# A change to a kernel

A Trainium2 kernel in Tile. Each change is traced through the code before it is run; then its result is given, and at the end why.

## The inputs

From the reference program:

~~~python
kernel_name = 'mk_gps_d1_gnn_r16_cd2c35'
~~~

The reference program's inputs, by name, type and shape:

~~~text
x: float32 [625, 1024]
src: int32 [20000]
dst: int32 [20000]
L0_gnn_W_self0: float32 [1024, 1024]
L0_gnn_W_neigh0: float32 [1024, 1024]
L0_gnn_b0: float32 [1024]
L0_gnn_W_self1: float32 [1024, 1024]
L0_gnn_W_neigh1: float32 [1024, 1024]
L0_gnn_b1: float32 [1024]
L0_mix_Wq: float32 [1024, 1024]
L0_mix_Wk: float32 [1024, 1024]
L0_mix_Wv: float32 [1024, 1024]
L0_mix_Wo: float32 [1024, 1024]
L0_mix_bo: float32 [1024]
L0_ffn_router_w: float32 [1024, 8]
L0_ffn_w1: float32 [8, 1024, 1024]
L0_ffn_w2: float32 [8, 1024, 1024]
L0_ffn_shared_gate_up: float32 [1024, 2048]
L0_ffn_shared_down: float32 [1024, 1024]
L0_ffn_shared_gate_w: float32 [1024, 1]
~~~

## The kernel

This version passes the check below. Parts that the changes do not touch are left out, as marked.

~~~python
from contextlib import ExitStack
import concourse.bass as bass
import concourse.tile as tile
from concourse import mybir
from concourse.bass import ds
from concourse._compat import with_exitstack
from concourse.masks import make_identity
F32 = mybir.dt.float32
F32R = mybir.dt.float32r
F16 = mybir.dt.float16
BF16 = mybir.dt.bfloat16
I32 = mybir.dt.int32
U32 = mybir.dt.uint32
AF = mybir.ActivationFunctionType
ALU = mybir.AluOpType
AX = mybir.AxisListType
N = 625
T = 128
NT = -(-N // T)
NP = N + 1
D = 1024
KT = D // 128
XP = NT * T
E = 20000
NG = 10
ET = 125
CH = E // (ET * NG)
EP = E // (2 * ET)
WIN = 128
SPAN = NP + WIN
BITS = 5
HW = 313
RING = 40
NE = 8
CAPS = (224, 224, 224, 160, 160, 160, 128, 128)
WIDE = 6
REG = sum(CAPS)
OVB = 8
ROWS = REG + OVB * 128
SPARE = NT * T - N
ALL = ROWS + -(-2 * SPARE // 32) * 32
TURNED = [(half, 2 * g + u) for g in range(2) for half in range(2) for u in range(2)]
RANKS = (0, 1, 2, 6, 3, 4, 5, 7)
WARM = 34
MORE = 3
PARTS = ((0, 314), (314, 312))
SPARTS = ((0, 3 * T), (3 * T, NP - 3 * T))
LEAD = 30
EPS = 1e-5
MAGIC = 1.5 * 2.0 ** 23
def rows(t):
    return slice(0, min(T, N - t * T))
def cols(t):
    return slice(t * T, min((t + 1) * T, N))
def pieces(t):
    n = min(T, N - t * T)
    m = n // 16 * 16
    return [(slice(t * T + a, t * T + b), slice(a, b)) for a, b in ((0, m), (m, n)) if b > a]
@with_exitstack
def gps_layer(ctx: ExitStack, tc: tile.TileContext, x, src, dst,
# ... lines 61 to 63 left out
    const = ctx.enter_context(tc.tile_pool(name="const", bufs=1))
    big = ctx.enter_context(tc.tile_pool(name="big", bufs=6))
    wts = ctx.enter_context(tc.tile_pool(name="wts", bufs=3))
    tmp = ctx.enter_context(tc.tile_pool(name="tmp", bufs=5))
    small = ctx.enter_context(tc.tile_pool(name="small", bufs=4))
    psum = ctx.enter_context(tc.tile_pool(name="psum", bufs=8, space=bass.MemoryType.PSUM))
    dram = ctx.enter_context(tc.tile_pool(name="dram", bufs=1, space=bass.MemoryType.DRAM))
    def slot_t(name, dt=F32R):
        t = big.tile([128, KT, XP], dt, name=name, tag="big")
        return t
    def slot_n(name, dt=F32):
        t = big.tile([128, NT, D], dt, name=name, tag="big")
        return t
    def bank(name="ps"):
        return psum.tile([128, 512], F32, name=name, tag="ps")
    def split(srcap, hi, lo, eng=None, order=lambda ins: ins):
        return (order(nc.scalar.copy(hi, srcap)), order((eng or nc.vector).tensor_sub(lo, srcap, hi.bitcast(F32))))
    class Stream:
        def __init__(self, ahead, pair=None):
            self.pair, self.one, self.ready = pair, None, []
            self.todo, self.loaded, self.ahead, self.raw = [], 0, ahead, {}
            self.used = 0
            self.stop, self.more = None, None
        def add(self, ap):
            self.todo.append(ap)
        def load(self, upto):
            while self.loaded < min(upto, len(self.todo), self.stop or upto):
                ap = self.todo[self.loaded]
                if callable(ap):
                    ap = self.todo[self.loaded] = ap()
                if self.one is not None:
                    r = self.one
                elif self.more is not None and self.loaded % 2:
                    r = self.more.tile([128, D], F32, name="wmore", tag="wmore", bufs=MORE)
                else:
                    r = wts.tile([128, D], F32, name="wraw", tag="wraw")
                v = r.rearrange("p (a b) -> p a b", b=ap.shape[2])
                dma = nc.sync.dma_start(v, ap)
                if self.loaded < 3:
                    tc.keep_in_program_order(dma)
                self.raw[self.loaded] = r
                self.loaded += 1
        def next(self, eng=None, into=None, **order):
            if self.ready:
                return self.ready.pop(0)
            i = self.used
            self.used += 1
            self.load(max(i + self.ahead, i + 1))
            ap = self.todo[i]
            r = self.raw.pop(i)
            if into is not None:
                hi, lo = into
            elif self.pair is not None:
                hi, lo = self.pair[:, i % 2, 0, :], self.pair[:, i % 2, 1, :]
            else:
                hi = wts.tile([128, D], F32R, name="whi", tag="whi")
                lo = wts.tile([128, D], F32R, name="wlo", tag="wlo")
            split(r, hi, lo, eng, **order)
            b = ap.shape[2]
            return (hi.rearrange("p (a b) -> p a b", b=b), lo.rearrange("p (a b) -> p a b", b=b))
    st = Stream(3)
    def cols_ap(w, o):
        return w.rearrange("(k p) n -> p k n", p=128)[:, :, o * 128:(o + 1) * 128]
    def rows_ap(w, half, u):
        return w.rearrange("(k p) n -> p k n", p=128)[:, 2 * u:2 * u + 2, half * 512:(half + 1) * 512]
    def row_aps(w):
        return [rows_ap(w, half, u) for half in range(2) for u in range(4)]
    def pair_aps(w):
        v = w.rearrange("(k p) n -> p k n", p=128)
        return [v[:, 4 * g:4 * g + 4, q * 256:(q + 1) * 256] for q in range(4) for g in range(2)]
    def add_ws(w, base=0):
        for o in range(KT):
            st.add(cols_ap(w, base + o))
    def add_ts(w):
        for ap in row_aps(w):
            st.add(ap)
# ... lines 140 to 147 left out
    for o in range(KT):
        st.add(cols_ap(sgu, o))
        st.add(cols_ap(sgu, KT + o))
    def turned_aps(w):
        return [rows_ap(w, half, u) for half, u in TURNED]
    turns, turn_v = None, {}
    def ranked(w, aps, r, i):
        if r not in turn_v:
            turn_v[r] = nc.sync.value_load(turns[0:1, r:r + 1], min_val=0, max_val=NE - 1)
        return aps(w[ds(turn_v[r], 1)].rearrange("e k n -> (e k) n"))[i]
    for r in RANKS:
        for w, aps in ((w1, pair_aps), (w2, row_aps)) if r < WIDE else ((w1, row_aps), (w2, turned_aps)):
            for i in range(8):
                st.add(lambda w=w, aps=aps, r=r, i=i: ranked(w, aps, r, i))
    st.stop = len(st.todo)
    add_ts(sdown)
    def ts_half(xh, xl, accs, first=True, last=True, step=None):
# ... lines 165 to 177 left out
    def ws_tile(xh, xl, accs, parts, last=True, w=None, step=None):
        wh, wl = w or st.next()
        for kt in range(KT):
            for (c0, n), ps in zip(parts, accs):
                c = slice(c0, c0 + n)
                s = last and kt == KT - 1
                nc.tensor.matmul(ps[:, :n], wh[:, kt, :], xh[:, kt, c], start=kt == 0, stop=False)
                nc.tensor.matmul(ps[:, :n], wh[:, kt, :], xl[:, kt, c], start=False, stop=False)
                nc.tensor.matmul(ps[:, :n], wl[:, kt, :], xh[:, kt, c], start=False, stop=s)
            if step:
                step()
    at_ctx = ExitStack()
    atp = at_ctx.enter_context(tc.tile_pool(name="atp", bufs=1))
    edge_ctx = ExitStack()
    edgep = edge_ctx.enter_context(tc.tile_pool(name="edgep", bufs=1))
    warm = const.tile([1, 1], F32, name="warm")
    nc.vector.memset(warm, 1.0)
    nc.scalar.activation(warm, warm, AF.Sqrt)
    epst = const.tile([128, 1], F32, name="epst")
    nc.vector.memset(epst, EPS)
    ident = const.tile([128, 128], F32, name="ident")
    make_identity(nc, ident)
    iota = edgep.tile([128, HW], F16, name="iota")
    nc.gpsimd.iota(iota, pattern=[[1, HW]], base=0, channel_multiplier=0,
                   allow_small_or_imprecise_dtypes=True)
    cold = edgep.tile([128, 512], BF16, name="cold")
# ... lines 204 to 207 left out
    mid = edgep.tile([128, 1], F32, name="mid")
    nc.gpsimd.memset(mid, MAGIC)
    def stats(xt, mv, half=None, order=None):
        st6 = half if half is not None else small.tile([128, 2, 6], F32, name="bnst")
        for h in range(2):
            if half is None:
                order(nc.vector.bn_stats(st6[:mv.shape[0], h, :], xt[:, h * 512:(h + 1) * 512]))
        (order or (lambda ins: ins))(nc.vector.bn_aggr(mv, st6[:mv.shape[0]]))
    def inv_std(var, y, z, a, order=lambda ins: ins):
        order(nc.scalar.activation(y, var, AF.Sqrt, bias=epst[:y.shape[0]]))
        order(nc.vector.tensor_scalar(a, var, EPS, None, op0=ALU.add))
        order(nc.vector.reciprocal(y, y))
        order(nc.vector.tensor_mul(z, y, y))
        order(nc.vector.scalar_tensor_tensor(z, z, -0.5, a, op0=ALU.mult, op1=ALU.mult))
        order(nc.vector.scalar_tensor_tensor(y, z, 1.5, y, op0=ALU.add, op1=ALU.mult))
    def normalise(eng, yt, xt, mean, y, z):
        if eng is nc.vector:
            nc.vector.tensor_scalar(yt, xt, mean, y, op0=ALU.subtract, op1=ALU.mult)
        else:
            nc.vector.scalar_tensor_tensor(z, mean, -1.0, y, op0=ALU.mult, op1=ALU.mult)
            nc.scalar.activation(yt, xt, AF.Identity, bias=z, scale=y)
    def by_k(nat):
        return nat.rearrange("p (c k) -> p k c", k=KT)
    def to_t(nat, t, hi, lo, order=None, both={}):
        for g in range(2):
            ps = bank("pst").rearrange("p (a b) -> p a b", b=128)
            for k in range(4):
                kt = 4 * g + k
                tr = nc.tensor.transpose(ps[:, k, rows(t)], nat[:, kt], ident[rows(t), rows(t)])
                if order:
                    order(tr)
            done = split(ps[:, :, rows(t)], hi[:, 4 * g:4 * g + 4, cols(t)], lo[:, 4 * g:4 * g + 4, cols(t)],
                         **both)
        return done
    def pad(*tiles):
        for t in tiles:
            nc.vector.memset(t[:, :, N:NP].bitcast(F32), 0.0)
    def recip(dsttile, a, scratch):
        nc.vector.reciprocal(dsttile, a)
        nc.vector.scalar_tensor_tensor(scratch, dsttile, -1.0, a, op0=ALU.mult, op1=ALU.mult)
        nc.vector.tensor_scalar(scratch, scratch, 2.0, None, op0=ALU.add)
        nc.vector.tensor_mul(dsttile, dsttile, scratch)
    xnh, xnl = slot_t("xnh"), slot_t("xnl")
    pad(xnh, xnl)
    ei = edgep.tile([EP, 2, 2 * ET], I32, name="ei")
    xts = big.tile([128, NT, D], F32, name="xts", tag="big")
    keep = tc.keep_in_program_order
    def load_x(t):
        for r, p in pieces(t):
            keep(nc.sync.dma_start(xts[p, t, :], x[r, :]))
# ... lines 258 to 264 left out
    lnv = const.tile([128, NT, 2], F32, name="lnv")
    nc.vector.memset(lnv, 1.0)
    lnt = const.tile([128, 3, NT], F32, name="lnt")
    def first_stats(t):
        stats(xts[rows(t), t, :], lnv[rows(t), t, :], order=keep)
    def first_scale(a, b):
        inv_std(lnv[:T, a:b, 1], *(lnt[:T, i, a:b] for i in range(3)), order=keep)
        keep(nc.vector.scalar_tensor_tensor(lnt[:T, 1, a:b], lnv[:T, a:b, 0], -1.0, lnt[:T, 0, a:b],
                                            op0=ALU.mult, op1=ALU.mult))
    def first_norm(t, eng):
        p = rows(t)
        y, z = lnt[p, 0, t:t + 1], lnt[p, 1, t:t + 1]
        if eng is nc.vector:
            keep(nc.vector.tensor_scalar(xts[p, t, :], xts[p, t, :], y, z, op0=ALU.mult, op1=ALU.add))
        else:
            keep(nc.scalar.activation(xts[p, t, :], xts[p, t, :], AF.Identity, bias=z, scale=y))
    def first_turn(t):
        return to_t(xts[rows(t), t, :].rearrange("p (k c) -> p k c", c=128), t, xnh, xnl, keep, dict(order=keep))
    edges = edgep.tile([EP, 2, 2 * ET], F32, name="edges")
    edt = edgep.tile([128, 2, 2, NG, CH // 2], F32, name="edt")
    esrc, edst = edt[:ET, 0], edt[:ET, 1]
    first_dst = edgep.tile([128, NG], F32, name="first_dst")
    first_col = edgep.tile([1, NG], I32, name="first_col")
    def turn_edges():
        pse = bank("psed")[:, :4 * EP].rearrange("p (a b) -> p a b", b=EP)
        for i in range(4):
            nc.tensor.transpose(pse[:ET, i, :], edges[:, i // 2, (i % 2) * ET:(i % 2 + 1) * ET], ident[:EP, :EP])
        keep(nc.scalar.copy(edt[:ET].rearrange("p a h g j -> p (a h) (g j)"), pse[:ET]))
        psf = bank("psf")
        nc.tensor.transpose(psf[:, :EP], edges[:, 1, 0:1].to_broadcast([EP, 128]), ident[:EP, :EP])
        keep(nc.scalar.copy(first_dst, psf[:, :EP].rearrange("p (g j) -> p g j", g=NG)[:, :, 0]))
    kbuf = big.tile([128, 4, NP], F32, name="kbuf", tag="big")
    fourth = big.tile([128, 2, D], F32R, name="fourth", tag="big")
    ksum = const.tile([128, KT], F32, name="ksum")
    krs = const.tile([128, KT], F32, name="krs")
    kscr = const.tile([128, KT], F32, name="kscr")
    def keys_back(o):
        ke = kbuf[:, o % 4, :N]
        for t0, n in ((0, NT - 1), (NT - 1, 1)):
            ps = bank("pskt").rearrange("p (a b) -> p a b", b=128)
            p = rows(t0)
            for t in range(n):
                nc.tensor.transpose(ps[p, t, :], ke[:, cols(t0 + t)], ident)
            nc.scalar.copy(knat[p, t0:t0 + n, o * 128:(o + 1) * 128], ps[p, :n, :])
    def keys_exp(o):
        ke = kbuf[:, o % 4, :N]
        mx = small.tile([128, 2], F32, name="mx")
        nc.vector.reduce_max(mx[:, 0:1], ke, axis=AX.X)
        nc.vector.tensor_scalar(mx[:, 1:2], mx[:, 0:1], -1.0, None, op0=ALU.mult)
        nc.scalar.activation(ke, ke, AF.Exp, bias=mx[:, 1:2], accum_out=ksum[:, o:o + 1])
# ... lines 315 to 327 left out
        c, ps = slice(c0, c0 + n), kps[0]
# ... lines 329 to 340 left out
    def keys_steps(n):
        for _ in range(n):
            k = ks[0]
            ks[0] += 1
            if 10 <= k < 4 * KT + 10 and k % 4 == 2:
                keys_exp((k - 10) // 4)
            if 14 <= k < 4 * KT + 14 and k % 4 == 2:
                keys_back((k - 14) // 4)
            if k < 8 * KT:
                keys_step(k)
    def keys_weights(o):
        wks[o] = st.next(into=(fourth[:, 0, :], fourth[:, 1, :]) if o == 3 else None, order=keep)
# ... lines 353 to 382 left out
    field = edgep.tile([128, 2, NG, CH // 2], F32, name="field")
    srow = edgep.tile([128, 2, NG, CH // 2], F32, name="srow")
    unit = edgep.tile([128, 2, NG, CH // 2], I32, name="unit")
# ... lines 386 to 394 left out
    hot = big.tile([128, RING, 2 * WIN], F16, name="hot", tag="big")
    packed = edgep.tile([128, SPAN], F32, name="packed")
    nc.gpsimd.memset(packed, 0.0)
    def one_hot(h, i, g):
        e = (slice(0, ET), i // 8, g, slice(i % 8, i % 8 + 1))
        nc.vector.tensor_scalar(h[:ET, :WIN], iota[:ET, :WIN], edst[e], None, op0=ALU.is_equal)
        return nc.vector.tensor_scalar(h[:ET, WIN:], iota[:ET, :WIN], srow[e], unit[e].bitcast(F32),
                                       op0=ALU.is_equal, op1=ALU.mult)
    pa, made, counted, hots = [None], [0], [0], []
    def one_hots(n):
        for _ in range(n):
            c = made[0]
            if c < NG * CH:
                made[0] += 1
                hots.append(one_hot(hot[:, c % RING, :], c % CH, c // CH))
    def count_group():
        pa[0] = bank("pa")
        for i in range(CH):
            h = hot[:ET, counted[0] % RING, :]
            counted[0] += 1
            nc.tensor.matmul(pa[0][:, :WIN], h[:, WIN:], h[:, :WIN], start=i == 0, stop=i == CH - 1)
    def place_group():
        g = counted[0] // CH - 1
        with tc.issue_after(hots[-1].ins):
            first_v = nc.vector.value_load(first_col[0:1, g:g + 1], min_val=0, max_val=N - 1)
        to = packed[:T, ds(first_v, WIN)]
        nc.vector.tensor_add(to, to, pa[0][:T, :WIN])
    b0n = const.tile([KT, 128], F32, name="b0n")
    nc.gpsimd.dma_start(b0n, b0.rearrange("(k p) -> k p", p=128))
    b0t = const.tile([128, KT], F32, name="b0t")
# ... lines 425 to 445 left out
    ath = atp.tile([128, NT, XP], F32R, name="ath")
    degs = const.tile([128, 5, NT], F32, name="degs")
    nc.gpsimd.memset(degs, 0.0)
    ones = const.tile([128, 128], F32R, name="ones")
    nc.vector.memset(ones.bitcast(F32), 1.0)
    dinv = const.tile([128, NP], F32, name="dinv")
    def unpack():
        for s in range(NT - 1, 0, -1):
            step = 2.0 ** (BITS * (s - 2))
            part = tmp.tile([128, NP], F32, name="part", tag="tmp")
            nc.scalar.activation(part[:T], packed[:T, :NP], AF.Identity, bias=mid[:T], scale=1.0 / step)
            nc.vector.tensor_scalar(ath[:T, s, :NP], part[:T], MAGIC, None, op0=ALU.subtract)
            nc.vector.scalar_tensor_tensor(packed[:T, :NP], ath[:T, s, :NP].bitcast(F32), -step, packed[:T, :NP],
                                           op0=ALU.mult, op1=ALU.add)
        nc.scalar.activation(ath[:T, 0, :NP], packed[:T, :NP], AF.Identity, scale=2.0 ** (2 * BITS))
        nc.vector.reduce_max(degs[:T, 4, 1:2], ath[:T, NT - 1, :NP].bitcast(F32), axis=AX.X)
    def inverse_degrees():
        nc.vector.tensor_scalar(degs[:T, 1, :], degs[:T, 0, :], 1.0, None, op0=ALU.max)
        recip(degs[:T, 2, :], degs[:T, 1, :], degs[:T, 3, :])
    few = const.tile([1, 4], F32, name="few")
    def degrees():
        for i, (c0, n) in enumerate(PARTS):
            ps = bank("psdg")
            for s in range(NT):
                nc.tensor.matmul(ps[:, :n], ones[rows(s), :], ath[rows(s), s, c0:c0 + n], start=s == 0, stop=s == NT - 1)
            nc.vector.reduce_sum(few[:, i:i + 1], ps[:1, :n], axis=AX.X)
            deg = tmp.tile([128, 2, PARTS[0][1]], F32, name="deg", tag="tmp")
            nc.vector.tensor_scalar(deg[:, 0, :n], ps[:, :n], 1.0, None, op0=ALU.max)
            recip(dinv[:, c0:c0 + n], deg[:, 0, :n], deg[:, 1, :n])
    rare = const.tile([1, 1], I32, name="rare")
    def look():
        ps = bank("psdm")
        for t in range(NT):
            nc.tensor.transpose(ps[rows(t), t:t + 1], dinv[:1, cols(t)], ident[:1, :1])
        for a, b in ((0, NT - 1), (NT - 1, NT)):
            nc.vector.tensor_copy(degs[rows(a), 2, a:b], ps[rows(a), a:b])
        nc.tensor.transpose(ps[:1, 128:128 + T], degs[:T, 4, 1:2], ident[:T, :T])
        nc.vector.reduce_max(few[:, 2:3], ps[:1, 128:128 + T], axis=AX.X)
        nc.vector.tensor_add(few[:, 0:1], few[:, 0:1], few[:, 1:2])
        nc.vector.tensor_scalar(few[:, 0:1], few[:, 0:1], float(E), None, op0=ALU.is_lt)
        nc.vector.scalar_tensor_tensor(rare, few[:, 2:3], 16.0, few[:, 0:1], op0=ALU.is_ge, op1=ALU.add)
    ard = dram.tile([NT * WIN, NP], F32, name="ard")
    atd = dram.tile([N, NP], F32R, name="atd")
    def recount():
        acc = tmp.tile([128, NP], F32, name="acc", tag="tmp")
        sep = tmp.tile([128, 2, HW], F32, name="sep", tag="tmp")
        ct = tmp.tile([128, HW], F32, name="ct", tag="tmp")
# ... lines 493 to 496 left out
        with tc.For_i(0, NT, 1) as r:
            nc.vector.memset(acc, 0.0)
            with tc.For_i(0, NG, 1) as g:
                ps = bank("pa")
                for i in range(CH):
                    h = tmp.tile([128, WIN + HW + 1], F16, name="hrare", tag="tmp")
# ... lines 503 to 513 left out
        for j in range(NT):
            aj = tmp.tile([128, NP], F32, name="aj", tag="tmp")
            nc.gpsimd.dma_start(aj[rows(j)], ard[cols(j), :])
            for s in range(NT):
                ps = bank("psat")
                nc.tensor.transpose(ps[rows(s), rows(j)], aj[rows(j), cols(s)], ident[rows(j), rows(j)])
                al = tmp.tile([128, T], F32R, name="al", tag="tmp")
                split(ps[rows(s), rows(j)], ath[rows(s), s, cols(j)], al[rows(s), rows(j)])
                nc.gpsimd.dma_start(atd[cols(s), cols(j)], al[rows(s), rows(j)])
        for t in range(NT):
            pt = bank("psdt")
            for s in range(NT):
                al = tmp.tile([128, T], F32R, name="al", tag="tmp")
# ... lines 527 to 531 left out
    def low_part(s):
        al = tmp.tile([128, NP], F32R, name="al", tag="tmp")
        nc.gpsimd.dma_start(al[rows(s), :N], atd[cols(s), :N])
        nc.vector.memset(al[rows(s), N:NP].bitcast(F32), 0.0)
        return al
    def inverse(t0, n):
        ps = bank("psd").rearrange("p (a b) -> p a b", b=128)
        for t in range(n):
            p = rows(t0 + t)
            nc.tensor.transpose(ps[:, t, p], degs[p, 2, t0 + t:t0 + t + 1].to_broadcast([p.stop, 128]), ident[p, p])
        c = slice(t0 * T, min((t0 + n) * T, N))
        nc.scalar.copy(dinv[:, c], ps.rearrange("p a b -> p (a b)")[:, :c.stop - c.start])
    xsd = dram.tile([ALL, D], F32, name="xsd")
    ysd = dram.tile([ALL, D], F32, name="ysd")
    zt = const.tile([128, 256], F32, name="zt")
    zrows = [(xsd, r) for r in range(0, ROWS, 256)] + [(ysd, r) for r in range(REG, ROWS, 256)]
    zrows = [(buf, r, min(256, ROWS - r)) for buf, r in zrows]
    def fill():
        for i, (buf, r, n) in enumerate(zrows):
            if i:
                nc.gpsimd.memset(zt, 0.0)
            else:
                nc.gpsimd.tensor_scalar(zt, hself[:, 7, :256], 0.0, 0.0, op0=ALU.max, op1=ALU.min)
            nc.gpsimd.dma_start(buf[r:r + n, :].rearrange("(p a) (c d) -> p (a c) d", p=128, d=256),
                                zt[:, None, :].to_broadcast([128, n // 32, 256]))
        nc.gpsimd.dma_start(ysd[ROWS:, :].rearrange("p (c d) -> p c d", d=256),
                            zt[:ALL - ROWS, None, :].to_broadcast([ALL - ROWS, 4, 256]))
    fill()
    qt = slot_t("qt", F32)
    def queries_back(half, t, q):
        qf, p = q.rearrange("p h d -> p (h d)"), rows(t)
        pt = bank("psqt").rearrange("p (a b) -> p a b", b=128)
        for k in range(4):
            nc.tensor.transpose(pt[:, k, p], qf[p, k * 128:(k + 1) * 128], ident[p, p])
        nc.scalar.copy(qt[:, 4 * half:4 * half + 4, cols(t)], pt[:, :, p])
    def queries(half, accs):
        for t in range(NT):
            p = rows(t)
            ps = accs[t][p, :].rearrange("p (h d) -> p h d", d=64)
            q = tmp.tile([128, 8, 64], F32, name="q", tag="tmp")
            qm = small.tile([128, 3, 8], F32, name="qm")
# ... lines 573 to 580 left out
    accs = [bank("psq") for _ in range(NT)]
    ts_half(xnh, xnl, accs)
    back = iter(list(queries(0, accs)))
    def queries_step(u):
        for a in (next(back, None), next(back, None)):
            if a:
                queries_back(*a)
        if u == 2:
            degrees()
    accs = [bank("psq") for _ in range(NT)]
    ts_half(xnh, xnl, accs, step=queries_step)
    back = iter(list(queries(1, accs)))
    mid_ctx = ExitStack()
    midp = mid_ctx.enter_context(tc.tile_pool(name="midp", bufs=1))
    def values_step(half, u):
        if half == 0:
            for a in (next(back, None), next(back, None)):
                if a:
                    queries_back(*a)
            if u == 3:
                look()
    vnat = None
    for half in range(2):
        accs = [bank("psv") for _ in range(NT)]
        ts_half(xnh, xnl, accs, step=lambda u: values_step(half, u))
# ... lines 606 to 611 left out
    cbd = midp.tile([128, KT, 128], F32, name="cbd")
    nc.gpsimd.memset(cbd, 0.0)
    for o in range(KT):
        ps = bank("psc")
# ... lines 616 to 633 left out
    bsums = big.tile([128, 2, D], F32, name="bsums", tag="big")
# ... lines 635 to 638 left out
    accd = dram.tile([N, D], F32, name="accd")
    for half in range(2):
        hs = slice(half * 512, (half + 1) * 512)
        accs = [bank("pso") for _ in range(NT)]
        ts_half(aoh, aol, accs)
        for t in range(NT):
            xr = tmp.tile([128, 512], F32, name="xr", tag="tmp")
# ... lines 646 to 652 left out
    def neighbours(xh, xl, gh, gl):
        for half in range(2):
            hs = slice(half * 512, (half + 1) * 512)
            accs = [bank("psg") for _ in range(NT)]
            ts_half(xh, xl, accs)
            for t in range(NT):
                split(accs[t][rows(t), :], gh[rows(t), t, hs], gl[rows(t), t, hs])
    g0h, g0l = slot_n("g0h", F32R), slot_n("g0l", F32R)
    neighbours(xnh, xnl, g0h, g0l)
    with tc.If(rare_v > 0, preferred_fallthrough_block=False):
        for s in range(NT):
            al = low_part(s)
            for o in range(KT):
                for c0, n in PARTS:
# ... lines 667 to 670 left out
                    lt = tmp.tile([128, NP], F32, name="lt", tag="tmp")
# ... lines 672 to 675 left out
    def hidden_low(o, hr):
        nc.vector.scalar_tensor_tensor(htl[:, o, :N], hr[:, :N], 0.0, hth[:, o, :N].bitcast(F32),
                                       op0=ALU.max, op1=ALU.subtract)
    hrs = None
    for group in ((0, 1, 2), (3, 4, 5), (6, 7)):
        accs = {o: [bank("psag") for _ in PARTS] for o in group}
        def part(o, s, g, a, start=False, stop=False):
            for (c0, n), ps in zip(PARTS, accs[o]):
                nc.tensor.matmul(ps[:, :n], g[rows(s), s, o * 128:(o + 1) * 128], a[rows(s), s, c0:c0 + n],
                                 start=start, stop=stop)
        for o in group:
            part(o, 0, g0h, ath, start=True)
        for o in group:
# ... lines 689 to 692 left out
            hr = tmp.tile([128, NP], F32, name="hr", tag="tmp")
# ... lines 694 to 705 left out
    for half in range(2):
        hs = slice(half * 512, (half + 1) * 512)
        accs = [bank("psx") for _ in range(NT)]
# ... lines 709 to 725 left out
    xst = const.tile([128, NT, 2, 6], F32, name="xst")
    def turn(tiles):
        for t in tiles:
            to_t(by_k(xfn[rows(t), t, :]), t, xfh, xfl, tc.keep_in_program_order)
    def last_mean(group, before=(), after={}):
        accs = {t: [bank("psm") for _ in range(2)] for t in group}
        def mean(t, s, a, g, start=False, stop=False):
            for h in range(2):
                nc.tensor.matmul(accs[t][h][rows(t), :], a[rows(s), s, cols(t)], g[rows(s), s, h * 512:(h + 1) * 512],
                                 start=start, stop=stop)
        for t in group:
            mean(t, 0, ath, g1h, start=True)
        for t in group:
            mean(t, 0, ath, g1l)
            for s in range(1, NT):
                if (t, s) == (group[0], 2):
                    turn(before)
                mean(t, s, ath, g1h)
                mean(t, s, ath, g1l, stop=s == NT - 1)
            for h in range(2):
                p = rows(t)
                xh = x2[p, t, h * 512:(h + 1) * 512]
                nc.vector.scalar_tensor_tensor(xh, accs[t][h][p, :], degs[p, 2, t:t + 1], xh,
                                               op0=ALU.mult, op1=ALU.add)
                nc.vector.bn_stats(xst[p, t, h, :], xh)
            last_norm(t)
            turn(after.get(t, ()))
    xfh, xfl, xfn = slot_t("xfh"), slot_t("xfl"), slot_n("xfn")
    nc.gpsimd.memset(xfn[96:, NT - 1, :], 0.0)
    pad(xfh, xfl)
    def last_norm(t):
        p = rows(t)
        stats(None, lnv[p, t, :], xst[:, t])
        y, z, a = (lnt[p, i, t:t + 1] for i in range(3))
        inv_std(lnv[p, t, 1:2], y, z, a)
        normalise(nc.scalar if t < NT - 1 else nc.vector, by_k(xfn[p, t, :]),
                  x2[p, t, :].rearrange("p (k c) -> p k c", k=KT), lnv[p, t, 0:1], y, z)
    last_mean((0, 1, 2))
# ... lines 764 to 767 left out
    late = ctx.enter_context(tc.tile_pool(name="late", bufs=1))
    rwf = late.tile([128, KT, 10], F32, name="rwf")
# ... lines 770 to 772 left out
    rwp = late.tile([128, KT, 2, 10], F32R, name="rwp")
    rwz = late.tile([128, KT, 2, 10], F32R, name="rwz")
# ... lines 775 to 777 left out
    lgt = late.tile([20, XP], F32, name="lgt")
    nc.gpsimd.memset(lgt[:, NP:], 0.0)
    def logits():
        for c0, n in PARTS:
            ps = bank("psr")
            c = slice(c0, c0 + n)
            for kt in range(KT):
                nc.tensor.matmul(ps[:20, :n], rwp[:, kt], xfh[:, kt, c], start=kt == 0, stop=False)
                nc.tensor.matmul(ps[:20, :n], rwz[:, kt], xfl[:, kt, c], start=False, stop=kt == KT - 1)
            nc.vector.tensor_copy(lgt[:20, c], ps[:20, :n])
    def shared_mul(o, g, u):
        for i, (c0, n) in enumerate(SPARTS):
            n = min(n, N - c0)
            sx = tmp.tile([128, 3 * T], F32, name="sgt", tag="tmp")
            nc.scalar.activation(sx[:, :n], g[i][:, :n], AF.Silu)
            nc.vector.tensor_mul(sx[:, :n], sx[:, :n], u[i][:, :n])
            done = split(sx[:, :n], sth[:, o, c0:c0 + n], stl[:, o, c0:c0 + n])
        return done[1].ins
    wg, wu = st.next(), st.next()
    ga, up = [bank("psga")], [bank("psup")]
    ws_tile(xfh, xfl, ga, SPARTS[:1], w=wg)
    turn((3,))
    ws_tile(xfh, xfl, up, SPARTS[:1], w=wu)
    to_t(by_k(xfn[rows(4), 4, :]), 4, xfh, xfl)
# ... lines 802 to 808 left out
    it8 = late.tile([128, NE], F32, name="it8")
    nc.gpsimd.iota(it8, pattern=[[1, NE]], base=0, channel_multiplier=0,
                   allow_small_or_imprecise_dtypes=True)
    onesb = late.tile([128, 128], BF16, name="onesb")
    nc.vector.memset(onesb, 1.0)
    before = late.tile([128, 128], BF16, name="before")
    jp = late.tile([128, 128], F32, name="jp")
    nc.gpsimd.iota(jp, pattern=[[1, 128]], base=0, channel_multiplier=-1,
                   allow_small_or_imprecise_dtypes=True)
    nc.vector.tensor_scalar(before, jp, 0.0, None, op0=ALU.is_gt)
    def rt(name, *shape, dt=F32):
        return late.tile([128, *shape], dt, name=name)
    bc = lambda ap, n: ap[:, :, None].to_broadcast([T, NT, n])
    b8 = lambda ap: ap[:, None, :].to_broadcast([T, NT, NE])
    scatters = []
    def after_scatters(dma):
        for name in scatters:
            tc.add_manual_dep(dma.ins, name, mybir.DependencyInfo(
                mybir.DependencyClass.Sync, mybir.DependencyReason.DATA), reason="the rows of every token")
    def expert_load(row, n):
        xb = late.tile([128, 2 * D], F32, name="xb")
        if n == 128:
            after_scatters(nc.gpsimd.dma_start(xb[:, :D], xsd[ds(row, 128), :]))
        else:
            for q in range(4):
                after_scatters(nc.gpsimd.dma_start(
                    xb[q * 32:(q + 1) * 32, :8 * n].rearrange("r (t f) -> r t f", f=256),
                    xsd[ds(row, n), q * 256:(q + 1) * 256].rearrange("(t r) f -> r t f", r=32)))
        return xb
    class Turn:
        def __init__(self, row, n, into=None):
            self.n, self.xb, self.xs, self.left = n, expert_load(row, n), into, None
            self.todo = [(t0, g) for t0 in range(0, n // 32, 4) for g in range(2)]
        def step(self):
            if self.left:
                split(*self.left)
                self.left = None
            if not self.todo:
                return
            n, xb = self.n, self.xb
            if self.xs is None:
                self.xs = big.tile([128, 2, KT, 128] if n == 128 else [128, KT, 2, n], F32R, name="xs", tag="big")
            xs = self.xs
            t0, g = self.todo.pop(0)
            k = slice(4 * g, 4 * g + 4)
            if n == 128:
                ps = bank("psxt").rearrange("p (a b) -> p a b", b=128)
                for i in range(4):
                    nc.tensor.transpose(ps[:, i, :], by_k(xb[:, :D])[:, 4 * g + i], ident)
                self.left = (ps, xs[:, 0, k, :], xs[:, 1, k, :])
            else:
                tb = min(4, n // 32 - t0)
                rows = xb[:, 256 * t0:256 * (t0 + tb)].rearrange("p (t c k) -> p t k c", k=KT, c=32)
                c = slice(32 * t0, 32 * (t0 + tb))
                raw = tmp.tile([128, 4, 32 * tb], F32, name="raw", tag="tmp")
                tc.keep_in_program_order(nc.vector.transpose(
                    raw.rearrange("p k (t r) -> p t k r", r=32), rows[:, :, k]))
                self.left = (raw, xs[:, k, 0, c], xs[:, k, 1, c], nc.gpsimd)
        def all(self):
            while self.todo or self.left:
                self.step()
            return self.xs
    def first(r):
        return sum(CAPS[:r])
    r8 = lambda ap, n=T: ap[:, None, :].to_broadcast([n, NE, NE])
    c8 = lambda ap, n=T: ap[:, :, None].to_broadcast([n, NE, NE])
    turns = rt("turns", NE, dt=I32)
    def scatter(k):
        nc.vector.tensor_add(slot[k], slf[:, k], token[:, 1 + k, :])
        for t in range(NT):
            sc = nc.gpsimd.indirect_dma_start(
                out=xsd[:, :], out_offset=bass.IndirectOffsetOnAxis(ap=slot[k][:, t:t + 1], axis=0),
                in_=xfn[:, t, :], in_offset=None)
            tc.declare_no_dep(sc.ins, group="scatter", reason="every slot is written once")
            tc.add_to_no_dep_group("scatter", sc.ins)
            scatters.append(sc.ins.name)
    for o in range(1, KT):
# ... lines 886 to 914 left out
        if o == 3:
            psn = bank("psn").rearrange("p (t e) -> p t e", e=NE)
            for t in range(NT + 1):
                for s in range(min(t, NT)):
                    nc.tensor.matmul(psn[:, t, :],
                                     onesb[rows(s), :], hot[rows(s), s, :],
                                     start=s == 0, stop=t == NT and s == NT - 1)
                if t < NT:
                    nc.tensor.matmul(psn[:T, t, :], before[rows(t), :T], hot[rows(t), t, :], start=t == 0, stop=True)
# ... lines 924 to 935 left out
            for r in range(1, NE):
                less = CAPS[r - 1] - CAPS[r]
                if less:
                    nc.vector.tensor_scalar(ovt[:T], rank[:T], float(r), 0.0, op0=ALU.subtract, op1=ALU.max)
                    nc.vector.scalar_tensor_tensor(base[:T], ovt[:T], -float(less), base[:T], op0=ALU.mult, op1=ALU.add)
                    nc.vector.tensor_scalar(ovt[:T], rank[:T], float(r), None, op0=ALU.is_ge)
                    nc.vector.scalar_tensor_tensor(cap[:T], ovt[:T], -float(less), cap[:T], op0=ALU.mult, op1=ALU.add)
            nc.vector.tensor_sub(over[:T], cnt, cap[:T])
            nc.vector.tensor_scalar(ovn[:T], over[:T], 0.0, None, op0=ALU.is_gt)
            for m in range(1, 4):
                nc.vector.scalar_tensor_tensor(ovn[:T], over[:T], 128.0 * m, ovn[:T], op0=ALU.is_gt, op1=ALU.add)
            ovb = rt("ovb", NE + 1)
            nc.vector.memset(ovb, 0.0)
            for e in range(NE):
                nc.vector.tensor_add(ovb[:T, e + 1:e + 2], ovb[:T, e:e + 1], ovn[:T, e:e + 1])
            nc.vector.tensor_scalar(ovt[:T], ovb[:T, :NE], 128.0, float(REG), op0=ALU.mult, op1=ALU.add)
            nc.vector.tensor_sub(ovt[:T], ovt[:T], cap[:T])
            nc.vector.tensor_sub(ovt[:T], ovt[:T], base[:T])
# ... lines 954 to 956 left out
            nc.vector.tensor_add(sm[:T], sm[:T], rk[:T, :NT, :])
            nc.vector.tensor_tensor(sm[:T], sm[:T], b8(base[:T]), op=ALU.add)
            slot = [rt(f"slot{k}", NT, dt=I32) for k in range(2)]
            slf, token = rt("slf", 2, NT), rt("token", 3, NT)
            nc.gpsimd.iota(token[:, 0, :], pattern=[[T, NT]], base=0, channel_multiplier=1,
                           allow_small_or_imprecise_dtypes=True)
            for k in range(2):
                nc.gpsimd.tensor_scalar(token[:, 1 + k, :], token[:, 0, :], float(N), None, op0=ALU.is_ge)
                nc.gpsimd.tensor_scalar(slf[:, k], token[:, 0, :], float(ROWS + k * SPARE - N), None, op0=ALU.add)
                nc.gpsimd.tensor_mul(token[:, 1 + k, :], token[:, 1 + k, :], slf[:, k])
            nc.gpsimd.tensor_scalar(token[:, 0, :], token[:, 0, :], float(N), None, op0=ALU.is_lt)
            for k in range(2):
                nc.vector.tensor_mul(sl[:T], sm[:T], oh[k][:T])
                nc.vector.reduce_sum(slf[:T, k], sl[:T], axis=AX.X)
                nc.vector.tensor_mul(slf[:, k], slf[:, k], token[:, 0, :])
            oe, oi = rt("oe", OVB), rt("oi", OVB + 1, dt=I32)
            for j in range(OVB):
                nc.vector.tensor_scalar(ovn[:1], ovb[:1, 1:], float(j), None, op0=ALU.is_le)
                nc.vector.reduce_sum(oe[:1, j:j + 1], ovn[:1], axis=AX.X)
            nc.vector.tensor_scalar(oi[:1, :OVB], oe[:1], float(NE - 1), None, op0=ALU.min)
            nc.vector.tensor_copy(oi[:1, OVB:], ovb[:1, NE:])
            nc.vector.tensor_tensor(above[:1], r8(rank[:1], 1), c8(it8[:1], 1), op=ALU.is_equal)
            nc.vector.tensor_tensor(above[:1], above[:1], r8(it8[:1], 1), op=ALU.mult)
# ... lines 980 to 986 left out
        if o == KT - 1:
            assert len(scatters) == 2 * NT
            turned = {RANKS[0]: Turn(first(RANKS[0]), CAPS[RANKS[0]])}
            turned[RANKS[0]].all()
        done = shared_mul(o, ga, up)
        if o == 4:
            with tc.issue_after(done):
                scatter(1)
    st.more, st.ahead = late, 3 + MORE
    def expert_wide(row, n, xs, early, nxt):
        rest = n - 128
        beside = rest <= 64
        he = big.tile([128, KT, 2 * n], F32R, name="he", tag="big")
        main, more = n + (rest if beside else 0), n + (0 if beside else 128)
        for q in range(KT // 2):
            ps = [bank("pse") for _ in range(2)]
            for g in range(2):
                wh, wl = st.next()
                if early and q:
                    early.step()
                for a in range(2):
                    for k in range(4):
                        kt = 4 * g + k
                        c = slice(a * 128, (a + 1) * 128)
                        def low():
                            nc.tensor.matmul(ps[a][:, :n], wl[:, k, c], xs[:, kt, 0, :], start=False, stop=False)
                        if kt == KT - 1:
                            low()
                        nc.tensor.matmul(ps[a][:, :2 * n], wh[:, k, c], xs[:, kt], start=kt == 0, stop=kt == KT - 1)
                        if kt < KT - 1:
                            low()
            s = tmp.tile([128, 2, n], F32, name="set", tag="tmp")
            for a in range(2):
                nc.scalar.copy(s[:, a, :], ps[a][:, n:2 * n])
                nc.vector.tensor_add(s[:, a, :], ps[a][:, :n], s[:, a, :])
            nc.scalar.activation(s, s, AF.Silu)
            h2 = he[:, 2 * q:2 * q + 2]
            if beside:
                nc.scalar.copy(h2[:, :, :n], s)
                for a0, b0, m in ((0, main, 128), (128, more, rest)):
                    nc.vector.tensor_sub(h2[:, :, b0:b0 + m], s[:, :, a0:a0 + m], h2[:, :, a0:a0 + m].bitcast(F32))
            else:
                split(s, h2[:, :, :n], h2[:, :, n:])
        for half in range(2):
            accs = [bank("psy") for _ in range(2)]
            for u in range(4):
                if half or u > 1:
                    nxt().step()
                wh, wl = st.next()
                rows_product(accs[0], lambda kt, p: he[:, kt, p * main:p * main + 128], u, wh, wl)
                if beside:
                    for k in range(2):
                        kt = 2 * u + k
                        f, e = kt == 0, kt == KT - 1
                        both = (accs[1][:2 * rest], he[:, kt, 128:128 + 2 * rest], wh[:, k, :])
                        low = (accs[1][:rest], he[:, kt, 128:n], wl[:, k, :])
                        for m in (low, both) if e else (both, low):
                            nc.tensor.matmul(*m, start=f and m is both, stop=e and m is both)
                else:
                    rows_product(accs[1][:rest], lambda kt, p: he[:, kt, 128 + p * n:n + p * n], u, wh, wl)
            expert_out(row, accs[:1], half, nc.vector.tensor_copy)
            y = tmp.tile([128, 512], F32, name="y", tag="tmp")
            if beside:
                nc.scalar.copy(y[:rest], accs[1][rest:2 * rest])
                nc.vector.tensor_add(y[:rest], accs[1][:rest], y[:rest])
            else:
                nc.vector.tensor_copy(y[:rest], accs[1][:rest])
            nc.gpsimd.dma_start(ysd[ds(row + 128, rest), half * 512:(half + 1) * 512], y[:rest])
    def expert_out(row, accs, half, copy):
        for b, acc in enumerate(accs):
            y = tmp.tile([128, 512], F32, name="y", tag="tmp")
            copy(y, acc)
            nc.gpsimd.dma_start(ysd[ds(row + b * 128, 128), half * 512:(half + 1) * 512], y)
    def rows_product(acc, h, u, wh, wl):
        for k in range(2):
            kt = 2 * u + k
            nc.tensor.matmul(acc, h(kt, 0), wh[:, k, :], start=kt == 0, stop=False)
            nc.tensor.matmul(acc, h(kt, 0), wl[:, k, :], start=False, stop=False)
            nc.tensor.matmul(acc, h(kt, 1), wh[:, k, :], start=False, stop=kt == KT - 1)
    def expert_narrow(row, xs, nxt):
        he = big.tile([128, 2, KT, 128], F32R, name="he", tag="big")
        s = [None, None]
        def turn(g):
            ps = bank("psht").rearrange("p (a b) -> p a b", b=128)
            for k in range(4):
                nc.tensor.transpose(ps[:, k, :], s[g][:, k * 128:(k + 1) * 128], ident)
            split(ps, he[:, 0, 4 * g:4 * g + 4, :], he[:, 1, 4 * g:4 * g + 4, :])
        for half in range(2):
            acc = bank("pse")
            for u in range(4):
                wh, wl = nxt()
                rows_product(acc, lambda kt, p: xs[:, p, kt], u, wh, wl)
                if half and u == 0:
                    turn(0)
            s[half] = tmp.tile([128, 512], F32, name="set", tag="tmp")
            nc.scalar.activation(s[half], acc, AF.Silu)
        accs = [bank("psy") for _ in range(2)]
        for i, (half, u) in enumerate(TURNED):
            wh, wl = nxt()
            rows_product(accs[half], lambda kt, p: he[:, p, kt], u, wh, wl)
            if i == 0:
                turn(1)
        for half in range(2):
            expert_out(row, accs[half:half + 1], half, nc.scalar.copy)
    def turn_of(i):
        r = RANKS[i]
        if r not in turned:
            turned[r] = Turn(first(r), CAPS[r])
        return turned[r]
    for i, r in enumerate(RANKS):
        xs = turned[r].xs
        if r >= WIDE:
            expert_narrow(first(r), xs, st.next)
            continue
        two = i + 2 < NE and RANKS[i + 1] >= WIDE
        turn_of(i + 1)
        expert_wide(first(r), CAPS[r], xs, turned[RANKS[i + 1]] if two else None,
                    lambda: turn_of(i + 2 if two else i + 1))
    st.stop = None
    st.load(st.used + st.ahead)
    st.ready = [st.next(), st.next()]
    n_over = nc.values_load(oi[0:1, OVB:OVB + 1], min_val=0, max_val=OVB)
    with tc.If(n_over > 0, preferred_fallthrough_block=False):
        with tc.For_i(0, n_over, 1) as j:
            ej = nc.values_load(oi[0:1, ds(j, 1)], min_val=0, max_val=NE - 1)
            row = REG + j * 128
            ovw = big.tile([128, 2, 2, D], F32R, name="ovw", tag="big")
            ov = Stream(1, pair=ovw)
            for w, aps in ((w1, row_aps), (w2, turned_aps)):
                for a in aps(w[ds(ej, 1)].rearrange("e k n -> (e k) n")):
                    ov.add(a)
            turn = Turn(row, 128)
            ov.one = turn.xb[:, D:]
            expert_narrow(row, turn.all(), ov.next)
    ys = [slot_n(f"ys{k}") for k in range(2)]
    for t in range(NT):
        for k in range(2):
            nc.gpsimd.indirect_dma_start(
                out=ys[k][:, t, :], out_offset=None, in_=ysd[:, :],
                in_offset=bass.IndirectOffsetOnAxis(ap=slot[k][:, t:t + 1], axis=0))
    for half in range(2):
        hs = slice(half * 512, (half + 1) * 512)
        accs = [bank("psz") for _ in range(NT)]
        ts_half(sth, stl, accs)
        for t in range(NT):
            r = rows(t)
            o = x2[r, t, hs]
            for k in range(2):
                nc.vector.scalar_tensor_tensor(o, ys[k][r, t, hs], top[r, t, k:k + 1], o, op0=ALU.mult, op1=ALU.add)
            nc.vector.scalar_tensor_tensor(o, accs[t][r, :], sg[r, t:t + 1], o, op0=ALU.mult, op1=ALU.add)
            for r, p in pieces(t):
                nc.sync.dma_start(out[r, hs], x2[p, t, hs])
_INS = ['x', 'src', 'dst', 'L0_gnn_W_self0', 'L0_gnn_W_neigh0', 'L0_gnn_b0', 'L0_gnn_W_self1',
# ... lines 1140 to 1142 left out
_OUTS = [((N, D), 'float32')]
def kernel(**inputs):
    import numpy as _np
    import concourse.bacc as _bacc
    import concourse.tile as _tile
    from concourse import mybir as _mybir
    from concourse.bass_utils import run_bass_kernel_spmd as _run
    nc = _bacc.Bacc("TRN2", target_bir_lowering=False, num_devices=1)
    arrays, args = {}, []
    for name in _INS:
        a = _np.ascontiguousarray(inputs[name])
        arrays[f"in_{name}_dram"] = a
        args.append(nc.dram_tensor(f"in_{name}_dram", a.shape, _mybir.dt.from_np(a.dtype), kind="ExternalInput").ap())
    for i, (shape, dtype) in enumerate(_OUTS):
        dt = _mybir.dt.from_np(_np.dtype(dtype))
        args.append(nc.dram_tensor(f"out_{i}_dram", shape, dt, kind="ExternalOutput").ap())
    with _tile.TileContext(nc) as tc:
        gps_layer(tc, *args)
    r = _run(nc, [arrays], core_ids=[0])
    got = tuple(r.results[0][f"out_{i}_dram"] for i in range(len(_OUTS)))
    return got[0]
~~~

## The check

Each version is built for the chip and then run in the instruction-level simulator with its race detector on. The run must end, and the outputs must be finite and agree with the reference within bounds. A version can fail by a data race, a semaphore race, a deadlock, NaN or inf, wrong values, a read of memory that it has not written, or a refusal by the build. The simulator fills memory that was never written with NaN and refuses most reads of bytes that still belong to an earlier tile. Tile gives a tile its slot at its first write; tiles of one tag take their slots in the order in which the code first writes them, while other ready work may be reordered; a deadlock over slots is found when the kernel is built.

## Change 1, to the kernel above

~~~diff
--- before.py
+++ after.py
@@ -993,7 +993,7 @@
             with tc.issue_after(done):
                 scatter(1)
     st.more, st.ahead = late, 3 + MORE
-    def expert_wide(row, n, xs, early, nxt):
+    def expert_wide(row, n, xs, early, nxt, aside=None):
         rest = n - 128
         beside = rest <= 64
         he = big.tile([128, KT, 2 * n], F32R, name="he", tag="big")
@@ -1044,6 +1044,8 @@
                             nc.tensor.matmul(*m, start=f and m is both, stop=e and m is both)
                 else:
                     rows_product(accs[1][:rest], lambda kt, p: he[:, kt, 128 + p * n:n + p * n], u, wh, wl)
+                if aside and (half, u) == (0, 0):
+                    aside(accs)
             expert_out(row, accs[:1], half, nc.vector.tensor_copy)
             y = tmp.tile([128, 512], F32, name="y", tag="tmp")
             if beside:
@@ -1063,8 +1065,9 @@
             nc.tensor.matmul(acc, h(kt, 0), wh[:, k, :], start=kt == 0, stop=False)
             nc.tensor.matmul(acc, h(kt, 0), wl[:, k, :], start=False, stop=False)
             nc.tensor.matmul(acc, h(kt, 1), wh[:, k, :], start=False, stop=kt == KT - 1)
-    def expert_narrow(row, xs, nxt):
-        he = big.tile([128, 2, KT, 128], F32R, name="he", tag="big")
+    def expert_narrow(row, xs, nxt, he=None):
+        if he is None:
+            he = big.tile([128, 2, KT, 128], F32R, name="he", tag="big")
         s = [None, None]
         def turn(g):
             ps = bank("psht").rearrange("p (a b) -> p a b", b=128)
@@ -1093,31 +1096,34 @@
         if r not in turned:
             turned[r] = Turn(first(r), CAPS[r])
         return turned[r]
+    def overflow(accs):
+        n_over = nc.values_load(oi[0:1, OVB:OVB + 1], min_val=0, max_val=OVB)
+        with tc.If(n_over > 0, preferred_fallthrough_block=False):
+            with tc.For_i(0, n_over, 1) as j:
+                ej = nc.values_load(oi[0:1, ds(j, 1)], min_val=0, max_val=NE - 1)
+                row = REG + j * 128
+                ovw = big.tile([128, 2, 2, D], F32R, name="ovw", tag="big")
+                ov = Stream(1, pair=ovw)
+                for w, aps in ((w1, row_aps), (w2, turned_aps)):
+                    for a in aps(w[ds(ej, 1)].rearrange("e k n -> (e k) n")):
+                        ov.add(a)
+                both = big.tile([128, 2, 2, KT, 128], F32R, name="both", tag="big")
+                turn = Turn(row, 128, both[:, 0])
+                ov.one = turn.xb[:, D:]
+                expert_narrow(row, turn.all(), ov.next, both[:, 1])
+            for acc in accs:
+                nc.tensor.matmul(acc[:64, :128], zt[:, :64], zt[:, :128], start=False, stop=False)
     for i, r in enumerate(RANKS):
         xs = turned[r].xs
         if r >= WIDE:
             expert_narrow(first(r), xs, st.next)
             continue
         two = i + 2 < NE and RANKS[i + 1] >= WIDE
-        turn_of(i + 1)
+        if i:
+            turn_of(i + 1)
         expert_wide(first(r), CAPS[r], xs, turned[RANKS[i + 1]] if two else None,
-                    lambda: turn_of(i + 2 if two else i + 1))
+                    lambda: turn_of(i + 2 if two else i + 1), None if i else overflow)
     st.stop = None
-    st.load(st.used + st.ahead)
-    st.ready = [st.next(), st.next()]
-    n_over = nc.values_load(oi[0:1, OVB:OVB + 1], min_val=0, max_val=OVB)
-    with tc.If(n_over > 0, preferred_fallthrough_block=False):
-        with tc.For_i(0, n_over, 1) as j:
-            ej = nc.values_load(oi[0:1, ds(j, 1)], min_val=0, max_val=NE - 1)
-            row = REG + j * 128
-            ovw = big.tile([128, 2, 2, D], F32R, name="ovw", tag="big")
-            ov = Stream(1, pair=ovw)
-            for w, aps in ((w1, row_aps), (w2, turned_aps)):
-                for a in aps(w[ds(ej, 1)].rearrange("e k n -> (e k) n")):
-                    ov.add(a)
-            turn = Turn(row, 128)
-            ov.one = turn.xb[:, D:]
-            expert_narrow(row, turn.all(), ov.next)
     ys = [slot_n(f"ys{k}") for k in range(2)]
     for t in range(NT):
         for k in range(2):
~~~

### Trace

1. Hunks in order.
   - `expert_wide` gains `aside=None`.
   - It calls `aside(accs)` in the down-projection loop at `(half, u) == (0, 0)`, while two PSUM banks hold open sums.
   - `expert_narrow` takes an optional `he`.
   - The overflow `If`/`For_i` becomes `overflow(accs)`. Its input and hidden tiles are halves of one tile `both`, tag "big", and it ends with two matmuls of `zt` into `accs`.
   - The rank loop skips the early `turn_of(i + 1)` at i=0 and passes `overflow` there.
   - The trailing `st.load`, `st.ready` and old overflow block are removed.

2. Where does `overflow` run? At i=0, r=0: `CAPS[0]` is 224, rest is 96, so `beside` is false. `RANKS[1]` is 1, below WIDE=6, so `two` is False and `early` is None. The call follows the kt=0,1 products of u=0 in both banks. For i=1 and above `aside` is None, so it runs once.

3. Do the "big" slots suffice? The pool has bufs=6. Tiles with later readers at the call are `x2`, `sth`, `stl` and `he`. The xs of rank 0 was last read by the q=3 matmuls, traced before. `xfn` was last read by the scatters, `xfh` and `xfl` by the shared products. Inside come `ovw` and `both`: 4 + 2 = 6. With separate xs and he there would be 7, which `both` avoids. Afterwards `turn_of(1)` needs one slot for its xs, and both inner tiles have no further users. The count is exactly six, with no cycle.

4. Can the block be placed before the q=3 reads of the old xs, although u=0 reads only kt 0 and 1 of `he`? `If` is scheduled as a discrete unit; the q loop is traced before it and needs nothing from it or from later code. The final matmuls on `accs` tie the unit after the u=0 products and before u=1. Earlier work does not wait on the unit, so the slot of xs can come free.

5. Shapes of `both`: 2·2·8·128·4 = 16384 bytes per partition, below the 5·1024·4 = 20480 of the largest tile under the tag. `both[:, 0]` is [128, 2, KT, 128], as `xs[:, 0, k, :]` and `xs[:, p, kt]` expect. `both[:, 1]` fits `he[:, 0, 4 * g:4 * g + 4, :]`. The pool does not grow.

6. Are both halves written before they are read? `Turn.all()` has todo (0,0) and (0,1); the steps fill k 0..3 and then 4..7, the last split by the `self.left` step. The inner `turn(0)` writes hidden kt 0..3. `TURNED` begins (0,0), (0,1), (1,0), (1,1), which use u=0,1, so kt 0..3. `turn(1)` comes after i=0 and fills kt 4..7 before (0,2) at i=4. All covered.

7. The `xb` tile has one buffer. Rank 0's `xb` was fully turned by `turned[RANKS[0]].all()`. Had `turn_of(1)` stayed before the call, its `xb` would be live with readers after the block, and the inner `xb` could never get the slot. `if i:` removes that. At i=0 the first `nxt()` is at half 0, u=2, after the call, and creates rank 1's load then.

8. Does rank 1 still get enough steps? n=224 gives n//32 = 7, so t0 is 0 and 4 with two g: four items and one trailing split, five steps. `if half or u > 1` gives u=2,3 and then four more: six. `xs = turned[r].xs` at i=1 is complete. Its raw tiles use tag "tmp", where nothing outer is held.

9. The weight stream across the block: `st` may hold three `wraw` and three `wmore` tiles. Does the inner stream want one of them? `ov.one = turn.xb[:, D:]` gives the raw buffer and `pair=ovw` gives hi/lo, so it takes none of `wraw`, `wmore`, `whi`, `wlo`. `ov.next` never calls `st.load`, so no `turn_v` entry gets cached inside a conditional block.

10. `xb[:, D:]` is rewritten by each inner weight load and read by `split`. Those are tracked accesses of one tile, and a load waits for the split before it. The lower half holds the tokens, so they do not overlap.

11. PSUM: two outer banks are held. The inner peak is a few more: `pse` with `psht`, or two `psy` with `psht`, and `psxt` before them. That is at most five or so of eight. The open sums keep their own banks. The Trainium skill page on PSUM says a `first_mm` clears bits only in its own bank and quadrants, so inner starts do not disturb them.

12. The zero matmuls: `acc[:64, :128]` with `zt[:, :64]` stationary and `zt[:, :128]` moving gives 64×128, K=128, fp32 out. `accs[1]` was written on partitions 0..95 and all 512 columns, `accs[0]` on 0..127. The named region therefore has its bits set in both, and `start=False` adds. Who last wrote `zt`? `fill()` sets it with memset 0.0 over [128, 256], and the first value is max 0, min 0. It lives in `const`. The sum adds 0 and cannot change a finite partial. When the branch is not taken nothing is added, which is equal.

13. Are the inputs of `overflow` ready? `oi` is written in the o==3 section. `scatter(1)` comes at o==4, and `assert len(scatters) == 2 * NT` holds before experts begin; `after_scatters` makes each load wait for all ten. Rows from REG of `ysd` are zeroed in `fill` and then overwritten by `expert_out`, a tracked DRAM tile. Rank outputs stay below REG, and the final gathers follow both.

14. Kept order: `ov.load` marks its first three DMAs, and `Turn(1).step` later marks a vector transpose. The marks point forward in program order only, so by themselves they form no cycle.

15. Removed tail: `st.stop = None` remains. At the next `st.next()`, i equals the old stop and `load(i + 6)` fetches the `sdown` pieces: six in flight, alternating three `wraw` and three `wmore`. `ready` is empty, so `next` returns the pieces in the same sequence. The body of `ts_half` is left out, but only prefetching moved.

16. Weighing: the riskiest accesses are the slots of `ovw` and `both` amid a live expert, closed by `both = big.tile(...)` and `if i:`, and the zero matmul on open sums, closed by the memset of `zt` and the u=0 writes. No fault was found; residual risk lies in the builder's treatment of open PSUM groups across a conditional loop. The forecast is a pass.

Verdict before the run: it passes the check (chance of passing: 83 in 100).

### Result

The version deadlocked.

~~~text
DeadlockException: Deadlock detected!
Tile psxt_7275 (needed by I-7245, BassTileLoopBlock from kernel.py::1102) is waiting for a slot of tag 'ps' of pool 'psum' (bufs=8); only 2 of that tag's slots are held (by psy_7210, psy_7211), but this control-flow block can't start until as many are free as its body uses.
If the tiles on a line above must be live at the same time, raise bufs= for their tag or give some of them another tag.
  line 1165, in kernel: with _tile.TileContext(nc) as tc:
~~~

## Trying a fix

The message says that the loop block needs more `ps` slots than are free: `psy_7210` and `psy_7211` hold two of eight, leaving six. `psxt_7275` is the loop's first bank. Its body asks for two `psxt`, two `pse`, two `psht` and two `psy` tiles, eight in all. Step 11 counted only those live together, but the block must find beforehand every slot its body uses. The line that set this off is `aside(accs)`, which runs the block while both `psy` sums of the wide expert are open; the zero matmuls and u=1 still need them. The body therefore must use at most six. In `expert_narrow` each `pse` bank is finished once its Silu has read it, so the two output sums can take those same tiles, leaving the outer sums and the placement alone.

~~~diff
--- before.py
+++ after.py
@@ -1070,4 +1070,5 @@
             he = big.tile([128, 2, KT, 128], F32R, name="he", tag="big")
         s = [None, None]
+        accs = [bank("pse") for _ in range(2)]
         def turn(g):
             ps = bank("psht").rearrange("p (a b) -> p a b", b=128)
@@ -1076,5 +1077,5 @@
             split(ps, he[:, 0, 4 * g:4 * g + 4, :], he[:, 1, 4 * g:4 * g + 4, :])
         for half in range(2):
-            acc = bank("pse")
+            acc = accs[half]
             for u in range(4):
                 wh, wl = nxt()
@@ -1084,5 +1085,4 @@
             s[half] = tmp.tile([128, 512], F32, name="set", tag="tmp")
             nc.scalar.activation(s[half], acc, AF.Silu)
-        accs = [bank("psy") for _ in range(2)]
         for i, (half, u) in enumerate(TURNED):
             wh, wl = nxt()
~~~

The body now names six `ps` tiles, exactly the six free slots. Each down-projection begins with start=True and waits for the Silu that read its bank; both Silus stand before these products in the code and need none of them, so no wait runs in a circle. Other tags should fit: two "big" tiles, four "tmp" tiles, one `xb`. A remaining risk is the exact count of six. A pass is more likely than not. Chance of passing: 73 in 100.

The patched version passed the check.

The pass confirms that six tiles in the loop body fit beside the two open `psy` banks; the patched version was not run on a chip. It cures the fault for the check and keeps the whole change. For half 0 the reuse asks for nothing new, since `turn(0)` already needs that Silu. The first products of half 1, at u=0 and u=1, read only what `turn(0)` wrote, so they now also depend on the second Silu; `turn(1)`, which stands before them in the code, needs that Silu too. Whether seven tiles would fit was not tested.

## Why change 1 failed

The deciding rule comes from the message: the block "can't start until as many are free as its body uses". No number for the body is printed there; the count of tiles bounds it. In the original kernel the same body stood after the rank loop, with no outer accumulation open across it, so the whole pool could come free. Only work ordered after the block can release the two held banks, so neither side could proceed.

On a chip. The build stops while the instructions are being ordered, so no program exists and nothing reaches a chip.

The trace in hindsight. Step 11 went wrong: "That is at most five or so of eight." It assumed that a loop block needs only its peak of simultaneously live banks, which it did not count exactly. By its own measure the peak is three: two `psy` and one `psht`. With a demand of three the block would have fitted, so the demand must be larger. Listing the `bank(` calls reached from `turn.all()` and `expert_narrow`, and adding the two in `accs`, was possible before the run. The patched version lowers that count of tiles, while its live peak is still three, and passes.

Step 4 relied on `If` being "a discrete unit" and noted that the unit sits between the u=0 and u=1 products, yet never asked what such a unit must have free while those sums stay open. Step 16 put the residual risk in open PSUM groups across a conditional loop, near the right place, but named neither `ps` slots nor a count and forecast a pass. Step 3 applied slot counting to `big`. The failure does not name that tag, and the patched version keeps the same `ovw` and `both`.

To carry over. When a Tile control-flow block stands at a point where outer tiles of a tag stay held until after it, add those held tiles to all the tiles of that tag that the body creates, not to the body's peak of live tiles, and compare the sum with `bufs`. A larger sum is a warning and not a proof of deadlock: `recount` creates `hrare` in a loop over `CH` = 16 under tag `tmp` with `bufs=5`, and that kernel passes.
